# A change to a kernel

A Trainium2 kernel in Tile for eight cores. Each change is traced through the code before it is run; then its result is given, and at the end why.

## The inputs

From the reference program:

~~~python
kernel_name = 'mk_cond_seq_d1_seqx_r2_440f1b'
~~~

The reference program's inputs, by name, type and shape, before any split over the cores:

~~~text
x: bfloat16 [8, 512, 576]
cond_1152: bfloat16 [8, 576]
L0_cond_qkv_w: bfloat16 [576, 1728]
L0_cond_qkv_b: bfloat16 [1728]
L0_cond_out_w: bfloat16 [576, 576]
L0_cond_out_b: bfloat16 [576]
L0_cond_w1: bfloat16 [576, 2304]
L0_cond_b1: bfloat16 [2304]
L0_cond_w2: bfloat16 [2304, 576]
L0_cond_b2: bfloat16 [576]
L0_cond_ada_w: bfloat16 [576, 3456]
L0_cond_ada_b: bfloat16 [3456]
~~~

## The kernel

This version passes the check below.

~~~python
import contextlib
from concourse import bass, mybir
from concourse.masks import make_identity
from concourse.libnrt import PhysicalAddress
from concourse.replica_groups import get_dma_mask_from_physical, logical_to_physical_core_id
BF = mybir.dt.bfloat16
F32 = mybir.dt.float32
I32 = mybir.dt.int32
AX = mybir.AxisListType.X
ACT = mybir.ActivationFunctionType
ALU = mybir.AluOpType
B, T, D, H, HD, E = 8, 512, 576, 16, 36, 4
F = E * D
EPS = 1e-6
KC = [(112 * i, 112) for i in range(4)] + [(448, 128)]
NT = T // 128
NM = F // 128
LIMIT = 70.0 * 6.0
def input_shard_spec():
    ax = ("core_a", "core_b", "hbm")
    return {"x": (ax, None, None), "cond_1152": (ax, None)}
def kernel(tc, ins, outs):
    nc = tc.nc
    x, c = ins["x"], ins["cond_1152"]
    qkv_w, qkv_b = ins["L0_cond_qkv_w"], ins["L0_cond_qkv_b"]
    out_w, out_b = ins["L0_cond_out_w"], ins["L0_cond_out_b"]
    w1, b1 = ins["L0_cond_w1"], ins["L0_cond_b1"]
    w2, b2 = ins["L0_cond_w2"], ins["L0_cond_b2"]
    ada_w, ada_b = ins["L0_cond_ada_w"], ins["L0_cond_ada_b"]
    out = outs[0]
    def row_ap(src, offset, dims):
        a = src[:].copy()
        return bass.AP(tensor=a.tensor, offset=a.offset + offset, ap=[list(d) for d in dims])
    with (
        tc.sbuf_pool(name="w", bufs=1) as wp,
        tc.sbuf_pool(name="act", bufs=1) as ap_,
        tc.sbuf_pool(name="p", bufs=5) as pp,
        tc.sbuf_pool(name="tmp", bufs=2) as tp,
        tc.tile_pool(name="dram", bufs=1, space=bass.MemoryType.DRAM) as dp,
        contextlib.ExitStack() as banks,
    ):
        def psum(ns, np_):
            banks.close()
            return (
                banks.enter_context(tc.psum_pool(name="ps_s", bufs=ns, reuse_waits="tile")),
                banks.enter_context(tc.psum_pool(name="ps_p", bufs=np_, reuse_waits="tile")),
            )
        pss, psp = psum(2, 4)
        identf = wp.tile([128, 128], F32, name="identf")
        make_identity(nc, identf[:])
        nc.scalar.preload_act_table_set("natural_log_exp_and_others")
        zero = wp.tile([128, T], BF, name="zero")
        nc.vector.memset(zero[:], 0.0)
        vec1 = wp.tile([32, 128], BF, name="vec1")
        vec2 = wp.tile([64, 128], BF, name="vec2")
        nc.vector.memset(vec1[:], 0.0)
        nc.vector.memset(vec2[:], 0.0)
        xt = wp.tile([128, NT, D], BF, name="xt")
        ada01 = wp.tile([128, 5, 2 * D], BF, name="ada01", tag="ada01")
        ada25 = wp.tile([128, 5, 4 * D], BF, name="ada25", tag="big")
        wqkv = wp.tile([128, 5, 3 * D], BF, name="wqkv", tag="wqkv")
        wo = wp.tile([128, 5, D], BF, name="wo")
        w1s = wp.tile([128, 5, F], BF, name="w1s")
        w2s = wp.tile([128, NM, D], BF, name="w2s")
        b2r = wp.tile([128, D], BF, name="b2r")
        bg = wp.tile([128, 4, 144], BF, name="bg")
        def load_kc(dst, src, c0, c1, eng, d0=None):
            e0 = c0 if d0 is None else d0
            e1 = e0 + c1 - c0
            eng.dma_start(out=dst[:112, 0:4, e0:e1], in_=src[0:448, c0:c1].rearrange("(k p) c -> p k c", p=112))
            eng.dma_start(out=dst[:, 4, e0:e1], in_=src[448:576, c0:c1])
        xv = x[0].rearrange("(p t) d -> p t d", t=NT)
        nc.sync.dma_start(out=xt[:, 0:2, :], in_=xv[:, 0:2, :])
        nc.sync.dma_start(out=xt[:, 2:4, :], in_=xv[:, 2:4, :])
        nc.scalar.dma_start(out=vec1[10:15, :], in_=row_ap(c, 0, [(112, 5), (1, 128)]))
        nc.sync.dma_start(out=vec1[0:10, :], in_=row_ap(ada_b, 0, [(D, 2), (112, 5), (1, 128)]))
        load_kc(ada01, ada_w, 0, 2 * D, nc.sync)
        for n in range(2):
            nc.gpsimd.dma_start(
                out=vec2[33 + 4 * n : 37 + 4 * n, :].rearrange("j (g d) -> j g d", g=4),
                in_=row_ap(qkv_b, n * D, [(144, 4), (36, 4), (1, 32)]),
            )
        qb = wp.tile([33, 2 * D], BF, name="qb")
        nc.gpsimd.dma_start(out=qb[32:33, :], in_=row_ap(qkv_b, 0, [(2 * D, 1), (1, 2 * D)]))
        nc.gpsimd.dma_start(out=vec2[0:18, :], in_=row_ap(b1, 0, [(128, NM), (1, 128)]))
        nc.gpsimd.dma_start(out=vec2[18:23, :], in_=row_ap(qkv_b, 2 * D, [(112, 5), (1, 128)]))
        for c0, c1 in ((0, 288), (D, D + 288), (288, D), (D + 288, 2 * D), (2 * D, 3 * D)):
            load_kc(wqkv, qkv_w, c0, c1, nc.sync)
        load_kc(ada25, ada_w, 2 * D, 6 * D, nc.sync, 0)
        for g in range(4):
            nc.sync.dma_start(out=bg[32 * g : 32 * g + 32], in_=row_ap(ada_b, 2 * D + 144 * g, [(0, 32), (D, 4), (1, 144)]))
        load_kc(wo, out_w, 0, D, nc.sync)
        nc.sync.dma_start(out=wo[112:113, 0, :], in_=row_ap(out_b, 0, [(D, 1), (1, D)]))
        nc.sync.dma_start(out=b2r[:], in_=row_ap(b2, 0, [(0, 128), (1, D)]))
        w2v = w2[:, :].rearrange("(k p) c -> p k c", p=128)
        def load_w2(a, b):
            nc.sync.dma_start(out=w2s[:, a:b, :], in_=w2v[:, a:b, :])
        load_w2(0, NM)
        load_kc(w1s, w1, 0, F, nc.sync)
        ident = wp.tile([128, 128], BF, name="ident")
        gm = wp.tile([128, 4], F32, name="gm")
        jm = wp.tile([128, 4], F32, name="jm")
        sm = wp.tile([128, 4], F32, name="sm")
        qm = wp.tile([128, 1], F32, name="qm")
        perm = wp.tile([128, 128], BF, name="perm")
        ones = wp.tile([128, 1], F32, name="ones")
        nhalf = wp.tile([128, 1], F32, name="nhalf")
        epsb = wp.tile([128, 1], F32, name="epsb")
        vT1 = wp.tile([128, 32], F32, name="vT1")
        vT2 = wp.tile([128, 64], F32, name="vT2")
        yT = ap_.tile([128, 5, T], BF, name="yT", tag="yT")
        qT = ap_.tile([128, 5, T], BF, name="qT", tag="qT")
        kT = ap_.tile([128, 8, T], BF, name="kT", tag="kT")
        V = ap_.tile([128, NT, H, HD + 1], BF, name="V", tag="V")
        qam = wp.tile([128, 5], F32, name="qam")
        kam = wp.tile([128, 5], F32, name="kam")
        wx = wp.tile([128, 5, 128], BF, name="wx")
        xb = ap_.tile([128, NT, D], F32, name="xb")
        scb = wp.tile([128, 5, 32], BF, name="scb")
        b2m = wp.tile([128, D], F32, name="b2m")
        attn = ap_.tile([128, NT, H, HD], BF, name="attn")
        atn = attn[:].rearrange("p t h d -> p t (h d)")
        x2 = ap_.tile([128, NT, D], F32, name="x2")
        aT = ap_.tile([128, 5, T], BF, name="aT")
        y2T = ap_.tile([128, 5, T], BF, name="y2T", tag="yT")
        ET = mybir.EngineType
        order = lambda: tc.manual_schedule(engines={ET.PE, ET.Activation, ET.DVE, ET.Pool})
        def mods_rows(ms, dt, eng):
            ps = psp.tile([128, 2, 144], F32, name="mrow_ps", tag="p")
            for kk, (k0, kn) in enumerate(KC):
                for g in range(4):
                    mov = ada25[:kn, kk, :].rearrange("p (m c) -> p m c", m=4)[:, ms, 144 * g : 144 * g + 144]
                    nc.tensor.matmul(ps[32 * g : 32 * g + 32], scb[:kn, kk, :], mov, start=kk == 0, stop=kk == 4)
            r = wp.tile([128, 2, 144], dt, name=f"mrow{dt}")
            nc.vector.tensor_add(r[:], ps[:], bg[:, ms, :])
            d = dp.tile([2, 4, 144], dt, name=f"mrow_d{dt}")
            eng.dma_start(out=d[:].rearrange("n g c -> g n c"), in_=r[:].rearrange("(g r) n c -> g r n c", g=4)[:, 0])
            return d
        def ln_stats(src, name):
            st = tp.tile([128, 2, 6], F32, name=name + "_st")
            for hf in range(2):
                nc.vector.bn_stats(st[:, hf, :], src[:, hf * 288 : hf * 288 + 288])
            mv = tp.tile([128, 2], F32, name=name + "_mv")
            nc.vector.bn_aggr(mv[:], st[:])
            return mv
        def ln_norm(src, t, mv, rs, name):
            xn = ap_.tile([128, D], BF, name=f"{name}_xn{t}", tag=f"xn{t}")
            nc.vector.tensor_scalar(xn[:], src, mv[:, 0:1], rs[:], ALU.subtract, ALU.mult)
            return xn
        def affine(eng, dst, src, mul, add):
            if eng == 0:
                nc.vector.tensor_scalar(dst, src, mul, add, ALU.mult, ALU.add)
            else:
                nc.scalar.activation(dst, src, ACT.Identity, bias=add, scale=mul)
        with order():
            nc.gpsimd.memset(ones[:], 1.0)
            nc.gpsimd.memset(nhalf[:], -0.5)
            nc.gpsimd.memset(epsb[:], EPS)
            for n in range(2):
                nc.gpsimd.tensor_copy(
                    vec2[32:33, :].rearrange("p (g n j d) -> p n g j d", g=4, n=2, j=4)[:, n],
                    qb[32:33, n * D : n * D + D].rearrange("p (j g d) -> p g j d", j=4, g=4)[:, :, :, 32:36],
                )
            nc.vector.tensor_copy(ident[:], identf[:])
            nc.vector.reduce_sum(gm[:], identf[:].rearrange("p (g r) -> p g r", g=4), axis=AX)
            for j in range(4):
                nc.vector.reduce_sum(jm[:, j : j + 1], identf[:].rearrange("p (g r) -> p g r", g=4)[:, :, 4 * j : 4 * j + 4], axis=mybir.AxisListType.XY)
            nc.vector.reduce_sum(sm[:], identf[:].rearrange("p (g r) -> p r g", g=4)[:, 16:20, :], axis=AX)
            nc.vector.reduce_sum(qm[:], jm[:], axis=AX)
            mvs, rss, xns = [], [], []
            ypair = [[None, None], [None, None]]
            qps = pss.tile([128, 2, T], F32, name="qps", tag="s")
            kps = pss.tile([128, 2, T], F32, name="kps", tag="s")
            qps = [qps[:, j, :] for j in range(2)]
            kps = [kps[:, j, :] for j in range(2)]
            def warm(n):
                for _ in range(n):
                    nc.tensor.matmul(qps[0], zero[:, 0:128], zero[:], start=True, stop=True)
            def ln1_rs(t):
                lv = tp.tile([128, 1], F32, name=f"lv{t}")
                nc.scalar.activation(lv[:], mvs[t][:, 1:2], ACT.Ln, bias=epsb[:])
                rs = tp.tile([128, 1], F32, name=f"rs{t}")
                nc.scalar.activation(rs[:], lv[:], ACT.Exp, scale=-0.5)
                rss.append(rs)
            def ln1_T(t, xn):
                if t % 2 == 0:
                    ypair[t // 2] = [psp.tile([128, 4, 256], BF, name=f"yps{t}{j}", tag="p") for j in range(2)]
                for kk, (k0, kn) in enumerate(KC):
                    nc.tensor.transpose(ypair[t // 2][kk % 2][:kn, kk // 2, t % 2 * 128 : t % 2 * 128 + 128], xn[:, k0 : k0 + kn], ident[:])
            m01_ps = [kps[1][:, 0:10]] * 2
            m01 = wp.tile([128, 10], F32, name="m01")
            def m01_mm(a, b):
                for ci in range(a, b):
                    c0 = KC[ci][0]
                    for kk, (k0, kn) in enumerate(KC):
                        for n in range(2):
                            nc.tensor.matmul(
                                m01_ps[ci][:, 2 * ci + n : 2 * ci + n + 1], ada01[:kn, kk, n * D + c0 : n * D + c0 + 128], sc[:kn, kk : kk + 1],
                                start=ci in (0, 2) and kk == 0 and n == 0, stop=kk == 4, skip_group_check=True,
                            )
            def m01_add(a, b):
                cs = slice(2 * a, 2 * b)
                bias = vT1[:, 0:10].rearrange("p (n c) -> p c n", n=2)[:, a:b, :]
                nc.vector.tensor_add(m01[:, cs].rearrange("p (c n) -> p c n", n=2), m01_ps[a][:, cs].rearrange("p (c n) -> p c n", n=2), bias)
            def y_evac(half, kks):
                for kk in kks:
                    kn = KC[kk][1]
                    affine(kk % 2, yT[:kn, kk, half * 256 : half * 256 + 256], ypair[half][kk % 2][:kn, kk // 2, :], m01[:kn, 2 * kk + 1 : 2 * kk + 2], m01[:kn, 2 * kk : 2 * kk + 1])
            warm(6)
            v_ps = psp.tile([128, 32], BF, name="v_ps", tag="p")
            nc.tensor.transpose(v_ps[:], vec1[:], ident[:32, :32])
            warm(5)
            mvs.append(ln_stats(xt[:, 0, :], "ln10"))
            nc.vector.tensor_copy(vT1[:], v_ps[:])
            nc.vector.tensor_scalar_add(vT1[:, 5:10], vT1[:, 5:10], 1.0)
            cT = vT1[:, 10:15]
            sig = wp.tile([128, 5], F32, name="sig")
            nc.scalar.activation(sig[:], cT, ACT.Exp, scale=-1.0)
            ln1_rs(0)
            mvs.append(ln_stats(xt[:, 1, :], "ln11"))
            ln1_rs(1)
            nc.vector.tensor_scalar_add(sig[:], sig[:], 1.0)
            nc.vector.reciprocal(sig[:], sig[:])
            xns.append(ln_norm(xt[:, 0, :], 0, mvs[0], rss[0], "ln1"))
            ln1_T(0, xns[0])
            sc = wp.tile([128, 5], BF, name="sc")
            nc.vector.tensor_mul(sc[:], sig[:], cT)
            xns.append(ln_norm(xt[:, 1, :], 1, mvs[1], rss[1], "ln1"))
            ln1_T(1, xns[1])
            warm(1)
            mvs.append(ln_stats(xt[:, 2, :], "ln12"))
            ln1_rs(2)
            mvs.append(ln_stats(xt[:, 3, :], "ln13"))
            ln1_rs(3)
            m01_mm(0, 2)
            m01_add(0, 2)
            y_evac(0, (0, 1))
            m01_ps += [psp.tile([128, 10], F32, name="m01b_ps", tag="p")] * 3
            m01_mm(2, 5)
            m01_add(2, 5)
            y_evac(0, (2, 3, 4))
            xns.append(ln_norm(xt[:, 2, :], 2, mvs[2], rss[2], "ln1"))
            xns.append(ln_norm(xt[:, 3, :], 3, mvs[3], rss[3], "ln1"))
            def heads_mm(ps, col, kk, cols, a=0):
                kn = KC[kk][1]
                for g in range(4):
                    c0 = col + HD * g
                    nc.tensor.matmul(ps[32 * g : 32 * g + 32, cols], wqkv[:kn, kk, c0 : c0 + 32], yT[:kn, kk, a + cols.start : a + cols.stop], start=kk == 0, stop=kk == 4)
            def qk_half(half, cols, pss_):
                for kk in range(5):
                    for col, ps in zip(cols, pss_):
                        heads_mm(ps, col, kk, slice(half * 256, half * 256 + 256))
            qk_half(0, (0, 144), qps)
            ln1_T(2, xns[2])
            ln1_T(3, xns[3])
            y_evac(1, range(5))
            qk_half(0, (D, D + 144), kps)
            v2_ps = psp.tile([128, 64], BF, name="v2_ps", tag="p")
            nc.tensor.transpose(v2_ps[:], vec2[:], ident[:64, :64])
            nc.vector.tensor_copy(vT2[:], v2_ps[:])
            qk_half(1, (0, 144), qps)
            qk_half(1, (D, D + 144), kps)
            nc.gpsimd.memset(perm[:], 0.0)
            pv4 = perm[:].rearrange("p (g r) -> p g r", g=4)
            nc.gpsimd.tensor_copy(pv4[:, :, 0:16], identf[:].rearrange("p (g r) -> p g r", g=4)[:, :, 16:32])
            for n in range(2):
                for kk, (k0, kn) in enumerate(KC):
                    nc.gpsimd.tensor_copy(
                        wx[:kn, kk, :].rearrange("p (g n j d) -> p n g j d", g=4, n=2, j=4)[:, n],
                        wqkv[:kn, kk, n * D : n * D + D].rearrange("p (j g d) -> p g j d", j=4, g=4)[:, :, :, 32:36],
                    )
            nc.gpsimd.memset(V[:, :, :, HD : HD + 1], 1.0)
            nc.gpsimd.tensor_copy(scb[:], sc[:].unsqueeze(2).broadcast_to([128, 5, 32]))
            nc.gpsimd.memset(aT[96:128, 0, :], 1.0)
            def proj(lhs_of):
                ps = psp.tile([128, T], F32, name="proj", tag="p")
                for kk, (k0, kn) in enumerate(KC):
                    nc.tensor.matmul(ps[:], lhs_of(kk, kn), yT[:kn, kk, :], start=kk == 0, stop=kk == 4)
                return ps
            def absmax(dst, src):
                nc.vector.tensor_reduce(dst, src, AX, ALU.max, apply_absolute_value=True)
            def qk_tile(k, j, ps, eng, a=0, b=T):
                dst, bias = (kT if k else qT)[:, j, :], vT2[:, 33 + 4 * k + j : 34 + 4 * k + j]
                if eng:
                    nc.scalar.activation(dst[:, a:b], ps, ACT.Identity, bias=bias)
                else:
                    nc.vector.tensor_scalar_add(dst[:, a:b], ps, bias)
                if b == T and not (k and j == 3):
                    absmax((kam if k else qam)[:, j : j + 1], dst)
            def qk_piece(k, j, a=0, b=T):
                ps = psp.tile([128, b - a], F32, name="hproj", tag="p")
                for kk in range(5):
                    heads_mm(ps, k * D + 144 * j, kk, slice(0, b - a), a)
                qk_tile(k, j, ps[:], 0, a, b)
            exm = wp.tile([128, 1], BF, name="exm")
            qk = wp.tile([128, 5], F32, name="qk")
            ex = wp.tile([128, T], BF, name="ex")
            kx = wp.tile([128, T], BF, name="kx")
            def extras():
                ps = proj(lambda kk, kn: wx[:kn, kk, :])
                nc.scalar.activation(ex[:], ps[:], ACT.Identity, bias=vT2[:, 32:33])
                absmax(exm[:], ex[:])
            def extras_k():
                ps = psp.tile([128, T], F32, name="kxps", tag="p")
                nc.tensor.matmul(ps[:], perm[:], ex[:], start=True, stop=True)
                nc.scalar.copy(kx[:], ps[:])
            def extras_max():
                ps = psp.tile([128, 1], F32, name="kxm", tag="p")
                nc.tensor.matmul(ps[:], perm[:], exm[:], start=True, stop=True)
                nc.vector.scalar_tensor_tensor(qk[:, 4:5], exm[:], qm[:], ps[:], ALU.mult, ALU.mult)
            def v_mm(t, h0, h1, a=0, b=5, ps=None):
                if ps is None:
                    ps = psp.tile([128, HD * (h1 - h0)], F32, name="vps", tag="p")
                for kk in range(a, b):
                    kn = KC[kk][1]
                    nc.tensor.matmul(ps[:, :], yT[:kn, kk, t * 128 : t * 128 + 128], wqkv[:kn, kk, 2 * D + HD * h0 : 2 * D + HD * h1], start=kk == 0, stop=kk == 4, skip_group_check=True)
                return ps
            def v_evac(t, h0, h1, ps, eng=0):
                dst, src = V[:, t, h0:h1, 0:HD], ps[:, :].rearrange("p (h d) -> p h d", d=HD)
                if eng:
                    nc.scalar.copy(dst, src)
                else:
                    nc.vector.tensor_copy(dst, src)
            def v_tile(t, h0, h1, eng=0):
                v_evac(t, h0, h1, v_mm(t, h0, h1), eng)
            def kx_tile(j):
                nc.vector.tensor_scalar(kT[:, 4 + j, :], kx[:], jm[:, j : j + 1], sm[:, j : j + 1], ALU.mult, ALU.add)
            qk_tile(0, 0, qps[0], 1)
            qk_tile(0, 1, qps[1], 1)
            qk_tile(1, 0, kps[0], 1)
            qk_tile(1, 1, kps[1], 1)
            extras()
            v_tile(0, 0, 8, 1)
            extras_k()
            nc.vector.tensor_scalar_mul(qT[:, 4, :], ex[:], qm[:])
            ps = v_mm(1, 0, 8, 0, 3)
            extras_max()
            v_mm(1, 0, 8, 3, 5, ps)
            v_evac(1, 0, 8, ps, 1)
            def bound_in(j0, j1):
                n = j1 - j0
                qkx = wp.tile([128, n], F32, name=f"qkx{j0}")
                if j1 == 4:
                    absmax(kam[:, 3:4], kT[:, 3, :])
                nc.vector.tensor_mul(qk[:, j0:j1], qam[:, j0:j1], kam[:, j0:j1])
                nc.vector.scalar_tensor_tensor(qkx[:], jm[:, j0:j1], qk[:, 4:5], qk[:, j0:j1], ALU.mult, ALU.add)
                qkm = wp.tile([128, 4, n], F32, name=f"qkm{j0}")
                nc.vector.tensor_mul(
                    qkm[:], qkx[:].unsqueeze(1).broadcast_to([128, 4, n]), gm[:].unsqueeze(2).broadcast_to([128, 4, n])
                )
                return qkm
            def bound_out(j0, j1, qkm, bound_ps):
                nc.tensor.matmul(bound_ps, ones[:], qkm[:].rearrange("p g j -> p (g j)"), start=True, stop=True, skip_group_check=True)
                bound = wp.tile([1, 1], F32, name=f"bound{j0}")
                nc.vector.reduce_max(bound[:], bound_ps, axis=AX)
                safe = wp.tile([1, 1], I32, name=f"safe{j0}")
                nc.vector.tensor_scalar(safe[:], bound[:], LIMIT, None, ALU.is_le)
                return safe
            def load_safe(safe):
                return nc.values_load(
                    safe[:], engines=[ET.PE, ET.DVE], min_val=0, max_val=1,
                    skip_runtime_bounds_check_because="a comparison gives 0 or 1",
                )
            def guard(j0, j1, safe_r, ps):
                with tc.If(safe_r < 1):
                    mx = tp.tile([128, 128], F32, name="mx")
                    nc.vector.memset(mx[:], 0.0)
                    for qt in range(NT):
                        sl = slice(qt * 128, qt * 128 + 128)
                        for j in range(j0, j1):
                            for g in range(4):
                                gs = slice(32 * g, 32 * g + 32)
                                nc.tensor.matmul(ps[:], qT[gs, j, sl], kT[gs, j, :], start=True, stop=False)
                                nc.tensor.matmul(ps[:], qT[gs, 4, sl], kT[gs, 4 + j, :], start=False, stop=True)
                                col = 32 * g + 16 + j
                                nc.vector.tensor_reduce(mx[:, col : col + 1], ps[:], AX, ALU.max, negate=True)
                        nc.tensor.transpose(ps[:, 0:128], mx[:], identf[:])
                        nc.vector.tensor_add(qT[:, 4, sl], qT[:, 4, sl], ps[:, 0:128])
            qkm = bound_in(0, 2)
            kx_tile(0)
            v_tile(2, 0, 8, 1)
            gps = psp.tile([128, T], F32, name="gps", tag="p")
            safe = bound_out(0, 2, qkm, gps[0:1, 0:8])
            v_tile(3, 0, 8, 1)
            ps = v_mm(0, 8, 12)
            guard(0, 2, load_safe(safe), gps)
            v_evac(0, 8, 12, ps)
        m2 = wp.tile([128, D], BF, name="m2")
        m5 = wp.tile([128, D], BF, name="m5")
        def scores(j, half, kp):
            P = pp.tile([128, 4, 2, 256], BF, name="P")
            ss = [pss.tile([128, 2, 2, 256], F32, name="s") for _ in range(2)]
            qs = slice(half * 256, half * 256 + 256)
            for kj, qj in ((j, j), (4 + j, 4)):
                for k2 in range(2):
                    ks = slice((2 * kp + k2) * 128, (2 * kp + k2) * 128 + 128)
                    for g in range(4):
                        gs = slice(32 * g, 32 * g + 32)
                        nc.tensor.matmul(
                            ss[g // 2][:, g % 2, k2, :], kT[gs, kj, ks], qT[gs, qj, qs],
                            start=qj == j and k2 == 0, stop=qj == 4, skip_group_check=True,
                        )
            for pr in range(2):
                nc.scalar.activation(P[:, 2 * pr : 2 * pr + 2], ss[pr][:], ACT.Exp, scale=1.0 / 6.0)
            return P
        def pv(u, half, Ps):
            pv_evac(u, half, pv_mm(u, half, Ps))
        def pv_mm(u, half, Ps):
            o = psp.tile([128, 2, 2, HD + 1], F32, name="o", tag="p")
            for hh in range(2):
                for qt in range(2):
                    for kt in range(NT):
                        P = Ps[kt // 2]
                        nc.tensor.matmul(o[:, qt, hh, :], P[:, 2 * (u % 2) + hh, kt % 2, qt * 128 : qt * 128 + 128], V[:, kt, 2 * u + hh, :], start=kt == 0, stop=kt == 3)
            return o
        def pv_evac(u, half, o):
            rz = tp.tile([128, 2, 2, 1], F32, name="rz")
            nc.vector.reciprocal(rz[:], o[:, :, :, HD : HD + 1])
            nc.vector.tensor_mul(attn[:, 2 * half : 2 * half + 2, 2 * u : 2 * u + 2, :], o[:, :, :, 0:HD], rz[:].broadcast_to([128, 2, 2, HD]))
        def attn_T(half, kks, eng=0, pool=None):
            ps = (pool or psp).tile([128, 4, 256], BF, name="aps", tag="s" if pool else "p")
            for n, kk in enumerate(kks):
                k0, kn = KC[kk]
                for j in range(2):
                    nc.tensor.transpose(ps[:kn, n, j * 128 : j * 128 + 128], atn[:, 2 * half + j, k0 : k0 + kn], ident[:])
            for n, kk in enumerate(kks):
                kn = KC[kk][1]
                dst, bias = aT[:kn, kk, half * 256 : half * 256 + 256], vT2[:kn, 18 + kk : 19 + kk]
                if eng or kk == 4:
                    nc.scalar.activation(dst, ps[:kn, n, :], ACT.Identity, bias=bias)
                else:
                    nc.vector.tensor_scalar_add(dst, ps[:kn, n, :], bias)
        halves = lambda v: v.rearrange("p (h c) -> p h c", h=2)
        def out_proj(t, a=0, b=10):
            if a == 0:
                xn2[t] = pss.tile([128, 2, T], F32, name="ops", tag="s")
            for hf, kk in [(0, 0), (0, 1), (0, 2), (1, 0), (1, 1), (1, 2), (0, 3), (0, 4), (1, 3), (1, 4)][a:b]:
                sl = slice(hf * 288, hf * 288 + 288)
                rn = KC[kk][1] + (1 if kk == 0 else 0)
                nc.tensor.matmul(xn2[t][:, hf, 0:288], aT[:rn, kk, t * 128 : t * 128 + 128], wo[:rn, kk, sl], start=kk == 0, stop=kk == 4)
        def residual(t):
            nc.vector.tensor_add(halves(x2[:, t, :]), xn2[t][:, :, 0:288], halves(xt[:, t, :]))
        def ln2_st(t):
            xn2[t] = tp.tile([128, 2, 6], F32, name=f"ln2{t}_st")
            for hf in range(2):
                nc.vector.bn_stats(xn2[t][:, hf, :], x2[:, t, hf * 288 : hf * 288 + 288])
        xn2 = {}
        def ln2a(t):
            mv = tp.tile([128, 2], F32, name=f"ln2{t}_mv")
            nc.vector.bn_aggr(mv[:], xn2[t][:])
            rs = tp.tile([128, 1], F32, name=f"rs{t}")
            if t < 2:
                lv = tp.tile([128, 1], F32, name=f"lv{t}")
                nc.scalar.activation(lv[:], mv[:, 1:2], ACT.Ln, bias=epsb[:])
                nc.scalar.activation(rs[:], lv[:], ACT.Exp, scale=-0.5)
            else:
                nc.vector.tensor_scalar_add(rs[:], mv[:, 1:2], EPS)
                nc.gpsimd.tensor_tensor(rs[:], rs[:], nhalf[:], ALU.pow)
            xn2[t] = (mv, rs)
        def ln2b(t):
            mv, rs = xn2[t]
            xn2[t] = ln_norm(x2[:, t, :], t, mv, rs, "ln2")
        def res2(t):
            nc.gpsimd.tensor_add(xb[:, t, :], x2[:, t, :], b2m[:])
        YK = [(0, 0, 0), (2, 0, 1), (1, 1, 0), (4, 1, 2), (3, 1, 1)]
        def y2_tr(t, ps):
            for kk, i, n in YK:
                k0, kn = KC[kk]
                nc.tensor.transpose(ps[i][:kn, n, t % 2 * 128 : t % 2 * 128 + 128], xn2[t][:, k0 : k0 + kn], ident[:])
        def y2_ev(half, ps):
            for kk, i, n in YK:
                kn = KC[kk][1]
                affine(kk % 2, y2T[:kn, kk, half * 256 : half * 256 + 256], ps[i][:kn, n, :], m34[:kn, 5 + kk : 6 + kk], m34[:kn, kk : kk + 1])
        def w1_tile(half, j):
            mts = range(4 * j, min(4 * j + 4, NM))
            cs = slice(half * 256, half * 256 + 256)
            ps = pss.tile([128, 4, 256], F32, name="hps", tag="s")
            for mt, kk in [(mt, kk) for mt in mts for kk in range(5)] if j else [(mt, kk) for kk, _, _ in YK for mt in mts]:
                kn = KC[kk][1]
                if j:
                    nc.tensor.matmul(ps[:, mt % 4, :], w1s[:kn, kk, mt * 128 : mt * 128 + 128], y2T[:kn, kk, cs], start=kk == 0, stop=kk == 4)
                else:
                    nc.tensor.matmul(
                        ps[:, mt, :], w1s[:kn, kk, mt * 128 : mt * 128 + 128], y2T[:kn, kk, cs],
                        start=kk == 0 and mt % 2 == 0, stop=kk == 3, skip_group_check=True,
                    )
            for mt in mts:
                nc.scalar.activation(hT[:, mt, cs], ps[:, mt % 4, :], ACT.Gelu_apprx_tanh, bias=vT2[:, mt : mt + 1])
        COLS = [[(0, 288), (288, 288)]] * 3 + [[(0, 288), (288, 288)]]
        def w2_tile(t, c0, cn):
            sl = slice(c0, c0 + cn)
            ps = psp.tile([128, cn], F32, name="fps", tag="p")
            for mt in range(NM):
                nc.tensor.matmul(ps[:], hT[:, mt, t * 128 : t * 128 + 128], w2s[:, mt, sl], start=mt == 0, stop=mt == NM - 1)
            nc.vector.tensor_add(fin[:, t, sl], ps[:], xb[:, t, sl])
        def scale_wo(kk, eng):
            rn = KC[kk][1] + (1 if kk == 0 else 0)
            eng.tensor_mul(wo[:rn, kk, :], wo[:rn, kk, :], m2[:rn, :])
        def scale_w2(a, b, eng=nc.vector):
            for mt in range(a, b):
                eng.tensor_mul(w2s[:, mt, :], w2s[:, mt, :], m5[:])
        def keep_warm(n):
            ps = psp.tile([128, T], F32, name="idle", tag="p")
            for _ in range(n):
                nc.tensor.matmul(ps[:], zero[:, 0:128], zero[:], start=True, stop=True)
        def fill(step):
            nonlocal safe
            if step < 2:
                qk_piece(step, 2)
            elif step < 6:
                qk_piece(step // 2 - 1, 3, step % 2 * 256, step % 2 * 256 + 256)
            elif step == 6:
                v_tile(1, 8, 12)
            elif step == 7:
                gps = psp.tile([128, T], F32, name="gps", tag="p")
                safe = bound_out(2, 4, qkm, gps[0:1, 0:8])
                o = pv_mm(3, 0, prev)
                guard(2, 4, load_safe(safe), gps)
                pv_evac(3, 0, o)
            elif step == 8:
                v_tile(2, 8, 12)
                v_tile(3, 8, 12)
            elif step == 9:
                v_tile(0, 12, 16)
                v_tile(1, 12, 16)
            elif step == 10:
                d = mods_rows(slice(0, 4, 3), BF, nc.sync)
                for n, r in ((0, m2), (1, m5)):
                    nc.sync.dma_start(out=r[:], in_=d[n : n + 1].rearrange("o g c -> o (g c)").broadcast_to([128, D]))
            elif 11 <= step < 13:
                v_tile(step - 9, 12, 16)
            elif step == 14:
                d = mods_rows(slice(1, 3), F32, nc.sync)
                nc.sync.dma_start(out=m34r[:], in_=row_ap(d, 0, [(D, 2), (112, 5), (1, 128)]))
            else:
                keep_warm(step // 7)
        def post(step):
            nonlocal qkm
            if step < 3:
                kx_tile(step + 1)
            if step == 5:
                qkm = bound_in(2, 4)
            if step in (11, 12):
                attn_T(step - 11, (0, 1))
            if step == 13:
                attn_T(0, (2,))
            if step >= 12:
                if step < 14:
                    scale_wo(step - 12, nc.gpsimd)
                    scale_wo(step - 10, nc.vector)
                if step == 14:
                    scale_wo(4, nc.vector)
                scale_w2(step - 12, step - 11, nc.gpsimd)
            if step == 15:
                scale_w2(4, 12, nc.gpsimd)
                nc.gpsimd.tensor_mul(b2m[:], m5[:], b2r[:])
        m34r = wp.tile([10, 128], F32, name="m34r")
        m34 = wp.tile([128, 10], F32, name="m34")
        pss, psp = psum(3, 2)
        with order():
            prev = Ps = None
            for step in range(16):
                j, half, kp = step // 4, step // 2 % 2, step % 2
                if kp == 0:
                    prev, Ps = Ps, []
                Ps.append(scores(j, half, kp))
                fill(step)
                if prev is not None and step != 7:
                    pj, ph = (j, 0) if half else (j - 1, 1)
                    pv(2 * pj + kp, ph, prev)
                post(step)
        hT = wp.tile([128, NM, T], BF, name="hT", tag="big")
        fin = ap_.tile([128, NT, D], BF, name="fin", tag="V")
        rA = wp.tile([128, 2, 7, D], BF, name="rA", tag="wqkv")
        rB = ap_.tile([128, 7, D], BF, name="rB", tag="kT")
        rC = wp.tile([128, 7, D], BF, name="rC", tag="ada01")
        recv = [rA[:, 0], rA[:, 1], rB, rC]
        with order():
            pv(6, 1, Ps)
            attn_T(0, (3, 4), 0, pss)
            pv(7, 1, Ps)
            out_proj(0)
            attn_T(1, (2, 3, 4), 1)
            residual(0)
            ln2_st(0)
            ln2a(0)
            out_proj(1)
            residual(1)
            ln2_st(1)
            ln2a(1)
            out_proj(2)
            ps = psp.tile([128, 10], F32, name="m34_ps", tag="p")
            nc.tensor.transpose(ps[:], m34r[:], identf[:10, :10])
            nc.vector.tensor_copy(m34[:, 0:5], ps[:, 0:5])
            nc.vector.tensor_scalar_add(m34[:, 5:10], ps[:, 5:10], 1.0)
            ln2b(0)
            out_proj(3, 0, 7)
            yps = [psp.tile([128, 3, 256], BF, name=f"yps2{i}", tag="p") for i in range(2)]
            y2_tr(0, yps)
            ln2b(1)
            y2_tr(1, yps)
            y2_ev(0, yps)
            out_proj(3, 7, 10)
            for t in range(2, 4):
                residual(t)
                ln2_st(t)
                ln2a(t)
            res2(0)
            res2(1)
            scale_w2(12, 14, nc.gpsimd)
            res2(2)
            res2(3)
            w1_tile(0, 0)
            ln2b(2)
            ln2b(3)
            w1_tile(0, 1)
            scale_w2(14, 18)
            w1_tile(0, 2)
            w1_tile(0, 3)
            w1_tile(0, 4)
            w2_tile(0, 0, 288)
            yps = [pss.tile([128, 3, 256], BF, name=f"yps2{i}", tag="s") for i in range(2)]
            y2_tr(2, yps)
            y2_tr(3, yps)
            y2_ev(1, yps)
            w2_tile(0, 288, 288)
            for t in range(1, 4):
                if t == 2:
                    for j in range(5):
                        w1_tile(1, j)
                for c0, cn in COLS[t]:
                    w2_tile(t, c0, cn)
        ov = out.rearrange("b (p t) d -> b p t d", t=NT)
        pieces = [(0, 0, D), (1, 0, D)] + [(t, c0, cn) for t in (2, 3) for c0, cn in COLS[t]]
        with tc.collective(replica_groups=[list(range(8))], shared_outs=[rA[:], rB[:], rC[:]], sems=len(pieces)) as cc:
            for arm in tc.SwitchCoreId([ET.Pool, ET.SP], n=128):
                r = arm.logical % 8
                tgt = PhysicalAddress.from_phys(logical_to_physical_core_id(arm.logical - r), arm.pa.node_id)
                mask_ = get_dma_mask_from_physical(arm.pa.phys, tgt.phys)
                if r == 0:
                    cc.wait_entry_barrier(synchronizes=[])
                    n = 0
                    for s in range(1, 8):
                        sp = logical_to_physical_core_id(arm.logical + s)
                        n += bin(get_dma_mask_from_physical(sp, arm.pa.phys)).count("1")
                for i, (t, c0, cn) in enumerate(pieces):
                    cs = slice(c0, c0 + cn)
                    if r:
                        cc.remote_dma(recv[t][:, r - 1, cs], fin[:, t, cs], remote_sem=cc.sems[i], pid=tgt.pnc, routing_id=tgt.rid, dma_engine_mask=mask_)
                    else:
                        cc.wait_inc(cc.sems[i], n, acquire=[recv[t][:, :, cs]])
                        nc.sync.dma_start(out=ov[0, :, t, cs], in_=fin[:, t, cs])
                        nc.sync.dma_start(out=ov[1:8, :, t, cs].rearrange("b p d -> p b d"), in_=recv[t][:, :, cs])
~~~

## The check

Each version is built for the chip and then run in the instruction-level simulator with its race detector on. The run must end, and the outputs must be finite and agree with the reference within bounds. A version can fail by a data race, a semaphore race, a deadlock, NaN or inf, wrong values, a read of memory that it has not written, or a refusal by the build. The simulator fills memory that was never written with NaN and refuses most reads of bytes that still belong to an earlier tile. Tile gives a tile its slot at its first write; tiles of one tag take their slots in the order in which the code first writes them, while other ready work may be reordered; a deadlock over slots is found when the kernel is built. The race detector takes semaphore waits and drains, with what follows from them, as order. Queue order serves between TensorE's matmuls and transposes, except in the row-tile case below; on another engine it does not order a compute instruction's write after an earlier compute instruction's read, whatever the distance. It also counts as data races, when nothing orders them, two engines on one PSUM bank and 32-partition quadrant, reads included; two matmuls from different row tiles of one tiling mode into one bank and quadrant; and two Pool instructions in which different Q7 cores both read or both write the same 16 partitions, the cores being counted from each operand's start partition. A wait on an engine's compute instruction covers its earlier compute instructions. Most reads of SBUF or PSUM bytes last written under another tensor's name are refused, padding included.

## Change 1, to the kernel above

~~~diff
--- before.py
+++ after.py
@@ -96,7 +96,9 @@
         def load_w2(a, b):
             nc.sync.dma_start(out=w2s[:, a:b, :], in_=w2v[:, a:b, :])
         load_w2(0, NM)
-        load_kc(w1s, w1, 0, F, nc.sync)
+        nc.sync.dma_start(out=w1s[:, 0:4, :], in_=w1[0:512, :].rearrange("(k p) c -> p k c", p=128))
+        for n in range(2):
+            nc.sync.dma_start(out=w1s[64 * n : 64 * n + 64, 4, 0 : F // 2], in_=w1[512:576, n * F // 2 : (n + 1) * F // 2])
         ident = wp.tile([128, 128], BF, name="ident")
         gm = wp.tile([128, 4], F32, name="gm")
         jm = wp.tile([128, 4], F32, name="jm")
@@ -459,33 +461,66 @@
             xn2[t] = (mv, rs)
         def ln2b(t):
             mv, rs = xn2[t]
-            xn2[t] = ln_norm(x2[:, t, :], t, mv, rs, "ln2")
+            xn2[t] = ap_.tile([128, 640], BF, name=f"ln2_xn{t}")
+            for a, b, c in ((0, D, 0), (512, D, 64)):
+                nc.vector.tensor_scalar(xn2[t][:, a + c : b + c], x2[:, t, a:b], mv[:, 0:1], rs[:], ALU.subtract, ALU.mult)
         def res2(t):
             nc.gpsimd.tensor_add(xb[:, t, :], x2[:, t, :], b2m[:])
-        YK = [(0, 0, 0), (2, 0, 1), (1, 1, 0), (4, 1, 2), (3, 1, 1)]
+        YK = [(0, 0, 0), (2, 0, 1), (1, 1, 0), (3, 1, 1), (4, 1, 2)]
         def y2_tr(t, ps):
             for kk, i, n in YK:
-                k0, kn = KC[kk]
-                nc.tensor.transpose(ps[i][:kn, n, t % 2 * 128 : t % 2 * 128 + 128], xn2[t][:, k0 : k0 + kn], ident[:])
+                nc.tensor.transpose(ps[i][:, n, t % 2 * 128 : t % 2 * 128 + 128], xn2[t][:, 128 * kk : 128 * kk + 128], ident[:])
         def y2_ev(half, ps):
             for kk, i, n in YK:
-                kn = KC[kk][1]
-                affine(kk % 2, y2T[:kn, kk, half * 256 : half * 256 + 256], ps[i][:kn, n, :], m34[:kn, 5 + kk : 6 + kk], m34[:kn, kk : kk + 1])
-        def w1_tile(half, j):
-            mts = range(4 * j, min(4 * j + 4, NM))
+                affine(kk % 2, y2T[:, kk, half * 256 : half * 256 + 256], ps[i][:, n, :], m34[:, 5 + kk : 6 + kk], m34[:, kk : kk + 1])
+        def w1_half(half):
             cs = slice(half * 256, half * 256 + 256)
-            ps = pss.tile([128, 4, 256], F32, name="hps", tag="s")
-            for mt, kk in [(mt, kk) for mt in mts for kk in range(5)] if j else [(mt, kk) for kk, _, _ in YK for mt in mts]:
-                kn = KC[kk][1]
-                if j:
-                    nc.tensor.matmul(ps[:, mt % 4, :], w1s[:kn, kk, mt * 128 : mt * 128 + 128], y2T[:kn, kk, cs], start=kk == 0, stop=kk == 4)
-                else:
-                    nc.tensor.matmul(
-                        ps[:, mt, :], w1s[:kn, kk, mt * 128 : mt * 128 + 128], y2T[:kn, kk, cs],
-                        start=kk == 0 and mt % 2 == 0, stop=kk == 3, skip_group_check=True,
-                    )
-            for mt in mts:
-                nc.scalar.activation(hT[:, mt, cs], ps[:, mt % 4, :], ACT.Gelu_apprx_tanh, bias=vT2[:, mt : mt + 1])
+            def full(mt, kk, start):
+                nc.tensor.matmul(
+                    ps[mt], w1s[:, kk, mt * 128 : mt * 128 + 128], y2T[:, kk, cs], start=start, stop=False, skip_group_check=True
+                )
+            def tails(n0, n1, first):
+                for n in range(n0, n1):
+                    for i in range(2):
+                        nc.tensor.matmul(
+                            ps[n + 9 * i], w1s[64 * i : 64 * i + 64, 4, n * 128 : n * 128 + 128], y2T[64 * i : 64 * i + 64, 4, cs],
+                            start=n % 2 == 0 and (i == 1 or not first), stop=False, skip_group_check=True,
+                        )
+            def fulls(mts):
+                for mt in mts:
+                    for kk in range(4):
+                        full(mt, kk, False)
+                    evac(mt)
+            def evac(mt):
+                nc.scalar.activation(hT[:, mt, cs], ps[mt], ACT.Gelu_apprx_tanh, bias=vT2[:, mt : mt + 1])
+            ps = {}
+            for m0 in (0, 9):
+                h = pss.tile([128, 4, 256], F32, name="hps", tag="s")
+                for i in range(4):
+                    ps[m0 + i] = h[:, i, :]
+            if half == 0:
+                for kk in (0, 2, 1, 3):
+                    for mt in range(4):
+                        full(mt, kk, kk == 0 and mt % 2 == 0)
+            tails(0, 4, half == 0)
+            if half == 0:
+                for mt in range(4):
+                    evac(mt)
+            else:
+                fulls(range(4))
+            fulls(range(9, 13))
+            h = pss.tile([128, 4, 256], F32, name="hps", tag="s")
+            for i in range(4):
+                ps[4 + i] = h[:, i, :]
+            for m0 in (13, 15):
+                h = psp.tile([128, 2, 256], F32, name="hpp", tag="p")
+                for i in range(2):
+                    ps[m0 + i] = h[:, i, :]
+            h = pss.tile([128, 2, T], F32, name="hps", tag="s")
+            for i in range(2):
+                ps[8 + 9 * i] = h[:, i, 0:256]
+            tails(4, 9, False)
+            fulls([13, 14, 15, 16, 4, 5, 6, 7, 8, 17])
         COLS = [[(0, 288), (288, 288)]] * 3 + [[(0, 288), (288, 288)]]
         def w2_tile(t, c0, cn):
             sl = slice(c0, c0 + cn)
@@ -531,7 +566,9 @@
                 v_tile(step - 9, 12, 16)
             elif step == 14:
                 d = mods_rows(slice(1, 3), F32, nc.sync)
-                nc.sync.dma_start(out=m34r[:], in_=row_ap(d, 0, [(D, 2), (112, 5), (1, 128)]))
+                rows = m34r[:].rearrange("(n k) c -> n k c", n=2)
+                nc.sync.dma_start(out=rows[:, 0:4], in_=row_ap(d, 0, [(D, 2), (128, 4), (1, 128)]))
+                nc.sync.dma_start(out=rows[:, 4].rearrange("n (r c) -> n r c", r=2), in_=row_ap(d, 512, [(D, 2), (0, 2), (1, 64)]))
             else:
                 keep_warm(step // 7)
         def post(step):
@@ -610,14 +647,10 @@
             scale_w2(12, 14, nc.gpsimd)
             res2(2)
             res2(3)
-            w1_tile(0, 0)
             ln2b(2)
             ln2b(3)
-            w1_tile(0, 1)
             scale_w2(14, 18)
-            w1_tile(0, 2)
-            w1_tile(0, 3)
-            w1_tile(0, 4)
+            w1_half(0)
             w2_tile(0, 0, 288)
             yps = [pss.tile([128, 3, 256], BF, name=f"yps2{i}", tag="s") for i in range(2)]
             y2_tr(2, yps)
@@ -626,8 +659,7 @@
             w2_tile(0, 288, 288)
             for t in range(1, 4):
                 if t == 2:
-                    for j in range(5):
-                        w1_tile(1, j)
+                    w1_half(1)
                 for c0, cn in COLS[t]:
                     w2_tile(t, c0, cn)
         ov = out.rearrange("b (p t) d -> b p t d", t=NT)
~~~

### Trace

1. The hunks in order.
- w1 load: `w1s[:, 0:4, :]` takes rows 0 to 511 in blocks of 128. Rows 512 to 575 go to `w1s[64n:64n+64, 4, 0:1152]`, split by column half.
- `ln2b`: new [128, 640] BF tiles `ln2_xn{t}` replace tag `xn{t}`.
- `YK`, `y2_tr` and `y2_ev` use full 128-row blocks.
- `w1_tile` becomes `w1_half`, with tags s and p, 128-row and 64-row matmuls, and new start flags.
- Step 14: `m34r` is loaded by two DMAs through a partition-split view.
- The tail calls `w1_half(0)` and `w1_half(1)`; `ln2b(2)`, `ln2b(3)` and `scale_w2(14, 18)` now precede all of the half-0 w1 work.

2. w1 indices. F = 2304 and F//2 = 1152 = 9·128. For n=0, i=0 the weights are rows 512..575, columns 0..127, giving mt 0. For i=1 partitions 64..127 hold columns 1152..1279, giving mt 9. At n=8, i=1 local columns 1024..1151 are global 2176..2303, giving mt 17. Columns 1152 and up of block 4 stay unwritten, and no tail slice passes 1152. This closes.

3. The normalised rows. The first `tensor_scalar` writes 0..575. The second has a=512, b=576, c=64, so it writes 576..639 from `x2` 512..575. Transposing columns 512..639 puts the tail on partitions 0..63 and again on 64..127. All 640 columns are written before `y2_tr`. `y2T[:, 4]` is full, and both its 64-row halves contract with the right weight rows.

4. SBUF space in bytes, with small tiles padded to 32. Pool w: 512+1024+512+4608+11520+23040+17280+5760+23040+20736+1152+1152+2304 = 112640. Its small and later tiles (`ident` through `m34`) add 12192, giving 124832. Pool act: yT 5120, qT 5120, kT 8192, V 4736, xb 9216, attn 4608, x2 9216, aT 5120, xn 4608, new 5120, giving 61056. P is 20480 and tmp about 3136. The total is 209504. The limit of 224 KiB less 16 KiB is about 208 KiB, so about 3.3 KB remain and it fits.

5. PSUM banks in `w1_half`. A [128, 4, 256] F32 tile is two banks. ps0,1 | ps2,3 lie in the first; ps9,10 | ps11,12 in the second; ps4,5 | ps6,7 in the third. ps13,14 and ps15,16 are one psp bank each, and ps8 | ps17 are the two banks of the fourth s tile. Do both row tiles ever hit one bank? i=0 writes ps[n] and i=1 writes ps[n+9]; n=0 gives banks A and C, n=4 gives E and G, n=8 gives the two banks of the last tile. Within each tile, every bank has only one 64-row tile. The fulls use the 128-row mode, a different tiling mode from the tails.

6. Start flags. Half 0: `full(0, 0, True)` clears bank A, mt 1 finds clear bits and overwrites, and mt 2 clears B. `tails(0, 4, True)` leaves ps0..3 without start, so it adds. ps9 at n=0 and ps11 at n=2 start their banks, while ps10 and ps12 overwrite on clear bits. Half 1: ps0 and ps2 also start in the tails. Tails 4..8 start ps4, 13, 6, 15, 8 and 17, each first in its bank. No start falls after a neighbour's partial sum. `stop=False` everywhere does not matter to the bits: `last_mm` acts as 0, and the group check is skipped.

7. Evacuation against matmul. `fulls` issues evac(0) on ACT, then fulls for mt 1 in the same bank. Tile serialises same-bank pairs of two engines within a tensor, so no collision remains. ACT does not change the bits.

8. Slots. Tag s has 3 slots and the half takes four tiles. The first is fully evacuated before the fourth is first written at n=8. First writes follow allocation order: ps0, ps9, ps4, ps8. Tag p: hpp for ps13 is first written at n=4 and hpp for ps15 at n=6, with both yps tiles already read by `y2_ev(0)`; in half 1 the fps tiles are already added out. No cycle forms.

9. Order of `ln2b(2)`. It needs `ln2a(2)`, which stands above it, and `w1_half(0)` does not feed it. This is only an order change in the code; DVE's own order is unchanged.

10. The m34r DMAs. `rows = m34r[:].rearrange("(n k) c -> n k c", n=2)` splits the partition axis of a [10, 128] SBUF tile. `rows[:, 0:4]` is [2, 4, 128]: dim 0 steps five partitions with count 2, and dim 1 steps one whole partition with count 4. Source offsets for n=1, k=3 are 576 + 384, which is right, so only the destination matters. Does dim 1 reach partitions 1, 2, 3 and 6, 7, 8? The Trainium skill's page "DMA: Bandwidth & Descriptors" says that an SBUF-side DMA pattern whose non-leading dim steps whole partitions builds and runs but mis-addresses. The partition comes from dim 0 only, and later steps are applied inside that partition's row. The exemption for shape registers is not visible here, since this is a plain static DMA on `nc.sync`.

11. Following that by hand. k=0 fills partitions 0 and 5. k=1..3 step inside partitions 0 and 5, past the 512-byte row of `m34r`. Partitions 1, 2, 3 and 6, 7, 8 receive nothing. The second DMA, `rows[:, 4]` viewed as (n, r, c), has one partition dim with step 5, so it does fill partitions 4 and 9. No other line writes `m34r`.

12. The consumer is `nc.tensor.transpose(ps[:], m34r[:], identf[:10, :10])`, which reads all ten partitions. Six would be memory never written. The removed line had `m34r[:]` as a two-dim destination and split only the DRAM side, so its partitions all came from dim 0. If the DMA were instead taken as flat partition addressing, all ten rows would be filled and `m34` would be right; the printed lines cannot exclude that treatment.

13. Weighing. The row-tile matmuls, bank starts, slots and space all close. The one fault that stands is the partition-stepping second dim of the `rows[:, 0:4]` destination. It does not depend on schedule and is met at the `m34r` transpose, before any w1 work. Forecast: a read of never-written rows of `m34r`. The main doubt is whether the check addresses that DMA as the chip does.

Verdict before the run: it reads memory that it has not written, or goes out of bounds (chance of passing: 42 in 100).

### Result

The version read memory that it had not written, or went out of bounds.

~~~text
concourse.bass_interp.WorkerFailure: Worker process crashed during simulation: 1 (exit code 1), 2 (exit code 1), 3 (exit code 1), 4 (exit code 1), 5 (exit code 1), 6 (exit code 1), 7 (exit code 1), 8 (exit code 1)
Worker 1 raised ValueError: m34r_733: access pattern [[640, 2], [1, 512]] at element offset 0, with 4-byte elements, spans bytes [0, 2048) of each partition, counted from the tensor's first byte there, but the tensor's bytes there are [0, 512). On trn2 a run past the end does not wrap into the next partition: it lands on whatever is allocated after the tensor in the same one. Keep the access inside the tensor, or allocate one tensor that covers the whole range
(The other workers' errors are in this exception's `raised`, and on stderr.)
~~~

## Trying a fix

Steps 10 to 12 found this fault. In the message, [[640, 2], [1, 512]] is `rows[:, 0:4]`: two partitions five apart, each running bytes 0 to 2048 where `m34r` has 512. Each group of rows needs a destination whose partitions come from dim 0.

~~~diff
--- before.py
+++ after.py
@@ -567,7 +567,7 @@
             elif step == 14:
                 d = mods_rows(slice(1, 3), F32, nc.sync)
-                rows = m34r[:].rearrange("(n k) c -> n k c", n=2)
-                nc.sync.dma_start(out=rows[:, 0:4], in_=row_ap(d, 0, [(D, 2), (128, 4), (1, 128)]))
-                nc.sync.dma_start(out=rows[:, 4].rearrange("n (r c) -> n r c", r=2), in_=row_ap(d, 512, [(D, 2), (0, 2), (1, 64)]))
+                for n in range(2):
+                    nc.sync.dma_start(out=m34r[5 * n : 5 * n + 4, :], in_=row_ap(d, n * D, [(128, 4), (1, 128)]))
+                    nc.sync.dma_start(out=m34r[5 * n + 4 : 5 * n + 5, :].rearrange("p (r c) -> p r c", r=2), in_=row_ap(d, n * D + 512, [(D, 1), (0, 2), (1, 64)]))
             else:
                 keep_warm(step // 7)
~~~

The four DMAs fill partitions 0 to 3, 4, 5 to 8 and 9, each within its 512-byte row, so the transpose reads ten written rows. Row 4 of each group repeats the last 64 values, as the doubled tail needs. No tile or byte of space is added, only two DMAs. The remaining risk is a second fault in `w1_half`, whose bank starts, row tiles and slots close when recounted. Chance of passing: 84 in 100.

The patched version passed the check.

The pass bears out that each group of `m34r` rows needs a destination with partitions from dim 0; the patched version was not run on a chip. The patch cures the fault and keeps the whole change, giving up only the single DMA per part. The code shows a smaller mend: `rows[:, 4]` steps partitions in dim 0 alone, so only the `rows[:, 0:4]` DMA had to be split. No run tested that split alone.

## Why change 1 failed

An SBUF-side DMA operand takes its partition from dim 0 alone; a later dim steps inside that partition's row. The rule is on the Trainium skill's page "DMA: Bandwidth & Descriptors", and the simulator applies it to the DMA itself. Before the change, `m34r[:]` was the whole destination and the split stood on the DRAM side. On a chip, by that page, the excess 1536 bytes land on whatever follows in the same partition, and rows 1 to 3 and 6 to 8 stay unwritten.

The trace in hindsight. The verdict named the right class and the right DMA. Step 10 decided it, with step 11 placing k=1..3 "past the 512-byte row of `m34r`". Step 13 is false on where it is met: "it is met at the `m34r` transpose". The run refused the access pattern of the DMA's own destination, not the later read of `m34r` by its transpose, so the forecast of "a read of never-written rows of `m34r`" was wrong in kind too. The result settles the doubt of steps 12 and 13 about flat partition addressing: the simulator addresses the DMA as the skill page says. The patched version passed with `w1_half` untouched, which agrees with steps 5 to 8.

To carry over. When a change splits the partition axis of an SBUF tile in a DMA operand, write out the steps: if a later dim steps whole rows with a count above 1, the access runs past the row inside one partition. By the skill page, a destination walked through a DGE shape register is exempt. Otherwise do the blocking on the DRAM side or with separate DMAs.
